# A change to a kernel

A Trainium2 kernel in raw Bass. Each change is traced through the code before it is run; then its result is given, and at the end why.

## The inputs

From the reference program:

~~~python
kernel_name = 'mk_xattn_ffn_d1_seqx_r4_1ec210'
~~~

The reference program's inputs, by name, type and shape:

~~~text
x: float32 [4, 512, 512]
ctx_512: float32 [4, 1601, 128]
L0_xattn_Wq: float32 [2048, 512]
L0_xattn_w_kc_q: float32 [16, 128, 384]
L0_xattn_w_kc_kv: float32 [16, 128, 128]
L0_xattn_W_qr: float32 [16, 384, 64]
L0_xattn_W_kr: float32 [16, 128, 64]
L0_xattn_Wo: float32 [512, 2048]
L0_ffn_router_w: float32 [512, 8]
L0_ffn_router_b: float32 [8]
L0_ffn_expert_w: float32 [8, 512, 512]
L0_ffn_expert_b: float32 [8, 512]
L0_ffn_proj_w: float32 [512, 512]
L0_ffn_proj_b: float32 [512]
L0_ffn_norm_w: float32 [512]
~~~

## The kernel

This version passes the check below. Parts that the changes do not touch are left out, as marked.

~~~python
from contextlib import ExitStack
import numpy as np
import concourse.bass as bass
from concourse import mybir
F32 = mybir.dt.float32
F32R = mybir.dt.float32r
U32 = mybir.dt.uint32
I32 = mybir.dt.int32
ACT = mybir.ActivationFunctionType
ALU = mybir.AluOpType
AX = mybir.AxisListType
P = 128
B, S, D = 4, 512, 512
L, C = 1601, 128
H, K, CQ, R = 16, 128, 384, 64
E = 8
LT = (L + P - 1) // P
LR = L - (LT - 1) * P
ST = S // P
KD = D // P
QT = CQ // P
CH = 402
CHUNKS = [(c * CH, min(CH, L + 1 - c * CH), min(CH, L - c * CH)) for c in range(4)]
GROUPS = [range(4 * g, min(4 * g + 4, LT)) for g in range(4)]
# ... lines 25 to 31 stand in the diff
         "x8": [P, 8, D]}
TILES = (2 * NT * P + E * (P - 1)) // P
TAU = TILES + 1
ROUND = 1.5 * 2.0 ** 23
SPLIT = (3, 0, 4, 1, 5, 2, 6, 7)
class Place:
    def __init__(self, h, n, b, made, p, two, fold, next_batch=None):
        self.h, self.n, self.b, self.made, self.p, self.two, self.fold, self.next_batch = h, n, b, made, p, two, fold, next_batch
    def has(self, d):
        return self.h is None or 0 <= self.h + d < H
def heads_of(eng, b, step, first=True, last=True):
    n0 = b * H
    for h in range(H + 1):
        step(Place(h, n0 + h, b, b * 28 + 2 * h, h % 2, h // 2 % 2, first, next_batch=None if last else b + 1))
def batches(eng, step):
    step(0, True, False)
    with eng.Fori(1, B - 1) as b:
        step(b, False, False)
    step(B - 1, False, True)
def build(nc, x, kv, w_first, w_keys, w_fold, router_w, router_b, expert_w, expert_b, proj_w,
          proj_b, norm_w, rope_q, rope_k, iota, out):
    with ExitStack() as ctx:
        sem = lambda name: ctx.enter_context(nc.semaphore(name))
        x1_dram = nc.dram_tensor("x1_scratch", (P, NT, D), F32).ap()
        fold_o = nc.dram_tensor("wo_scratch", (H, P, D), F32).ap()
# ... lines 57 to 72 left out
        with ExitStack() as mem:
            experts(nc, mem, sem, x1_dram, x1_stored, early, experts_in, weights_in, expert_w, proj_w, expert_b,
                    everyone(norm_w), out)
def attention(nc, mem, sem, x, kv, w_first, w_keys, w_fold, fold_o, rope_q, rope_k, x1_dram, x1_stored,
              expert_inputs):
    sb = lambda name, shape, dt=F32: mem.enter_context(nc.sbuf_tensor(name, shape, dt))
    pair = lambda name, shape: (sb(name + "_hi", shape, F32R), sb(name + "_lo", shape, F32R))
    over = lambda stack, name, shape: stack.enter_context(nc.sbuf_tensor(name, shape, F32))
    with ExitStack() as shared:
        kv_in = over(shared, "kv_in", [P, LT, C])
        trig_k = over(shared, "trig_k", [P, 2, LT, C // 2])
    xnT = pair("xnT", [P, KD, S])
    wq_hi = sb("wq_hi", [P, D], F32R)
# ... lines 86 to 93 stand in the diff
    qr_hi = sb("qr_hi", [P, QT, S], F32R)
    cos_q = sb("cos_q", [P, QT, S])
    sin_q = sb("sin_q", [P, QT, S])
    with ExitStack() as shared:
        x_next = over(shared, "x_next", [P, ST, D])
        stats = over(shared, "stats", [P, ST, 6])
        mv = over(shared, "mv", [P, ST, 2])
        var, std, rstd = (over(shared, name, [P, ST]) for name in ("var", "std", "rstd"))
    with ExitStack() as shared:
        straight = over(shared, "straight", [P, QT, S])
    qr = (qr_hi, sb("qr_lo", [P, QT, S], F32R))
# ... lines 105 to 114 stand in the diff
    qc = [qc0, pair("qc1", [P, S])]
    ctxT = pair("ctxT", [P, S])
    e32 = sb("e32", [P, LK])
    x1 = sb("x1", [P, ST, D])
    wo_in = sb("wo_in", [P, D])
    ident = sb("ident", [P, P])
    mx = sb("mx", [P, 4])
    nmax = sb("nmax", [P, 2, ST])
    sums = sb("sums", [P, 2, ST, 4])
    rsum = sb("rsum", [P, ST])
    recip = sb("recip", [P, 2, ST])
    with ExitStack() as shared:
        kv_r, kv_t = over(shared, "kv_r", [P, LT, C]), over(shared, "kv_t", [P, LT, C])
    eT = [pair(f"eT{f}", [P, LT, HW]) for f in (0, 1)]
    psum = lambda name, shape: mem.enter_context(nc.psum_tensor(name, shape, F32))
    score_bank = psum("score_bank", [P, 4, 512])
    turn_bank = [psum(f"turn_bank{i}", [P, 4, P]) for i in (0, 1)]
    ctx_bank = psum("ctx_bank", [P, S])
    item_bank = psum("item_bank", [P, 512])
# ... lines 134 to 142 left out
    ident_zero, ident_ready, pad_ready = sem("ident_zero"), sem("ident_ready"), sem("pad_ready")
# ... lines 144 to 148 left out
    wr_hi, wr_lo = sem("wr_hi"), sem("wr_lo")
# ... lines 150 to 156 left out
    qc_ready, qc_hi, qc_lo = sem("qc_ready"), sem("qc_hi"), sem("qc_lo")
    op_ready, op_done = sem("op_ready"), sem("op_done")
    f32 = lambda ap: ap.bitcast(F32)
    with nc.Block() as block:
        @block.sync
        def _(sp):
            one = lambda t, h: t[bass.ds(h, 1)].rearrange("a p n -> (a p) n")
            def load_inputs(b, first):
                if not first:
                    sp.wait_ge(qc_ready, b * H)
                sp.dma_start(x_next[:], x[bass.ds(b, 1)].rearrange("a (t p) d -> p (a t) d", p=P)).then_inc(x_in, 16)
                sp.wait_ge(pad_ready, b + 1)
                kv_b = kv[bass.ds(b, 1)]
                sp.dma_start(kv_in[:, 0:LT - 1, :], kv_b[:, 0:(LT - 1) * P].rearrange("a (t p) c -> p (a t) c", p=P)).then_inc(kv_loaded, 16)
                sp.dma_start(kv_in[0:LR, LT - 1, :], kv_b[:, (LT - 1) * P:L].rearrange("a p c -> (a p) c")).then_inc(kv_loaded, 16)
                sp.dma_start(trig_k[:], rope_k).then_inc(rotary_in, 16)
            def load_residual(b, first):
                if not first:
                    sp.wait_ge(x1_stored, b * 16)
                sp.dma_start(x1[:], x[bass.ds(b, 1)].rearrange("a (t p) d -> p (a t) d", p=P)).then_inc(x1_loaded, 16)
            def load_query(h, before):
                if before is not None:
                    sp.wait_ge(qa_ready, before)
# ... lines 180 to 186 stand in the diff
                    sp.wait_ge(wk_lo, before)
                sp.dma_start(wk_in[:], one(w_keys, h)).then_inc(wk_loaded, 16)
            def load_out(h, before):
                sp.wait_ge(wo_lo, before)
                sp.dma_start(wo_in[:], one(fold_o, h)).then_inc(wo_loaded, 16)
            def load_fold(h):
                if not (isinstance(h, int) and h == 0):
                    sp.wait_ge(made_o, h)
                sp.dma_start(fold_in[:], one(w_fold, h)).then_inc(fold_loaded, 16)
            def store_o(h):
                sp.wait_ge(copied_o, h + 1)
                sp.dma_start(one(fold_o, h), wo_in[:]).then_inc(o_stored, 16)
            def place_keys(n, two, p, i):
                lo, width, _ = CHUNKS[2 * p + i]
                a, b = (f32(t[:, lo:lo + width]) for t in kr[two])
                high, low = (f32(t[:, 0:width]) for t in new_keys)
                sp.wait_ge(kr_lo, n * 2 + (i + 5))
                sp.dma_start(a[0:R], high[0:R]).then_inc(a_placed, 16)
                sp.dma_start(a[R:P], low[0:R]).then_inc(a_placed, 16)
                sp.dma_start(b[R:P], high[R:P]).then_inc(b_placed, 16)
                sp.dma_start(b[0:R], low[R:P]).then_inc(b_placed, 16)
            def load_weights(b, first, last):
                n0 = b * H
# ... lines 210 to 235 left out
                load_residual(b, first)
                if not first:
                    sp.wait_ge(o_stored, H * 16)
                at = lambda h: lambda d: 0 <= h + d < H
                for h in range(H - 1):
                    place(h, h // 2 % 2, h % 2, at(h))
                if not last:
                    load_inputs(b + 1, False)
                place(H - 1, 1, 1, at(H - 1))
                if first:
                    store_o(H - 1)
            load_inputs(0, True)
# ... lines 248 to 258 stand in the diff
                                    pattern=[[-1, P]], channel_multiplier=1).then_inc(ident_ready, 1)
            def low(out, full, high):
                return nc.gpsimd.tensor_tensor(out, full, f32(high), ALU.subtract)
            def first_low(n):
# ... lines 263 to 270 stand in the diff
            def rope(n, m):
                pool.wait_ge(rope_mult, n * 3 + max(2, m + 1))
                nc.gpsimd.tensor_tensor(straight[:, m, :], straight[:, m, :], turned_q[:, m, :], ALU.add).then_inc(rope_sum, 1)
            def rope_low(n, m):
                pool.wait_ge(rope_hi, n * 3 + (m + 1))
                low(qr[1][:, m, :], straight[:, m, :], qr[0][:, m, :]).then_inc(rope_lo, 1)
            def head(at):
                n = at.n
                if at.has(1):
                    rotary_low(n + 1)
                if at.has(2):
                    keys_low(n + 2, at.p)
                if at.has(-1):
                    pool.wait_ge(wo_hi, n)
                    low(wo[1][:], wo_in[:], wo[0][:]).then_inc(wo_lo, 1)
# ... lines 286 to 294 left out
            def batch(b, first, last):
                n0 = b * H
# ... lines 297 to 306 left out
        def _(pe):
            def split_product(out, w, xx, first, last):
                nc.tensor.matmul(out, w[0], xx[0], start=first, stop=False)
                nc.tensor.matmul(out, w[0], xx[1], start=False, stop=False)
                return nc.tensor.matmul(out, w[1], xx[0], start=False, stop=last)
            def keys(n, p, c, bank):
# ... lines 313 to 315 left out
                split_product(bank[:, 0:width], [w[:] for w in wk[p]], [k[:, lo:lo + width] for k in kvT],
                              True, True).then_inc(kr_ready, 1)
            def keys_between(at, i):
# ... lines 319 to 321 left out
                else:
                    pe.wait_ge(rope_mult, n * 3 + 3)
                lo, width, _ = CHUNKS[2 * at.p + i]
                split_product(item_bank[:, 0:width], [w[:] for w in wk[1 - at.p]],
                              [k[:, lo:lo + width] for k in kvT], True, True).then_inc(kr_ready, 1)
            def keys_taken(at, i):
                pe.wait_ge(kr_lo, at.n * 2 + (i + 5))
            def chain_a(n):
                pe.wait_ge(wq_lo, n + 1)
                for k in range(KD):
                    w = [t[:, k * P:(k + 1) * P] for t in wq]
                    mm = split_product(item_bank[:], w, [t[:, k, :] for t in xnT], k == 0, k == KD - 1)
# ... lines 334 to 340 stand in the diff
                w = [t[:, m * P:(m + 1) * P] for t in wr]
# ... lines 342 to 357 stand in the diff
                        pe.wait_ge(a_placed, at.made * 32)
                        pe.wait_ge(b_placed, at.made * 32)
                if t > 0 or at.h != 0:
                    pe.wait_ge(exp_done, at.n * 16 + (4 * t + c - 3))
                q = [w[:, t * P:(t + 1) * P] for w in qc[at.p]]
                k = kr[at.two][at.p][:, lo:lo + width]
                nc.tensor.matmul(score_bank[:, c, 0:width], q[0], k, start=True, stop=False)
                nc.tensor.matmul(score_bank[:, c, 0:width], q[1], k, start=False, stop=True).then_inc(scores_ready, 1)
            def turn(n, h, t, g, added=None):
                if g < 3:
                    last_key = min((GROUPS[g][-1] + 1) * P, L)
                    pe.wait_ge(exp_done, n * 16 + (4 * t + -(-last_key // CH)))
# ... lines 370 to 373 left out
                for i, lt in enumerate(GROUPS[g]):
                    rows = min(P, L - lt * P)
                    mm = nc.tensor.transpose(turn_bank[g % 2][0:rows, i, :], e32[:, lt * P:lt * P + rows], ident[:])
                mm.then_inc(e_turned, 1)
# ... lines 378 to 382 left out
            def context(n, half, part, first=False):
# ... lines 384 to 389 left out
                for lt in range(LT):
                    rows = min(P, L - lt * P)
                    mm = nc.tensor.matmul(out, kvl[kp][0:rows, lt, :], eT[half][ep][0:rows, lt, :],
                                          start=(part == 0 and lt == 0), stop=(part == 2 and lt == LT - 1))
                if part == 2:
                    mm.then_inc(pv_done, 1)
            def project(at, j):
# ... lines 397 to 408 left out
                split_product(out, [t[:, j * P:(j + 1) * P] for t in ctxT], [t[:] for t in wo], True, True).then_inc(op_ready, 1)
# ... lines 410 to 497 left out
            def turn_inputs(b, first, g):
# ... lines 499 to 502 left out
                if g < 4:
                    pe.wait_ge(xn_ready, b * 4 + (g + 1))
                    for k in range(KD):
                        mm = nc.tensor.transpose(turn_bank[g % 2][:, k, :], xn[g % 2][:, k * P:(k + 1) * P], ident[:])
                else:
                    if g == 4:
                        pe.wait_ge(kv_roped, b * 2 + 2)
                    for i, lt in enumerate(GROUPS[g - 4]):
                        mm = nc.tensor.transpose(turn_bank[g % 2][:, i, :], kv_r[:, lt, :], ident[:])
                mm.then_inc(pro_turned, 1)
            def batch(b, first, last):
                n0 = b * H
# ... lines 515 to 520 left out
                turn_inputs(b, first, 5)
                chain_b(n0, 1)
                turn_inputs(b, first, 6)
                chain_b(n0, 2)
                if not first:
                    pe.wait_ge(exp_done, n0 * 16)
                pe.wait_ge(pro_lo, b * 8 + 6)
                keys(n0, 0, 0, score_bank[:, 0])
                keys(n0, 0, 1, score_bank[:, 1])
                pe.wait_ge(pro_lo, b * 8 + 7)
                keys(n0, 0, 2, score_bank[:, 2])
                turn_inputs(b, first, 7)
                chain_c(n0)
# ... lines 534 to 540 stand in the diff
            def hi(out, in_):
                return nc.scalar.activation(out, in_, ACT.Copy)
            def chain_hi(n, m):
                act.wait_ge(rope_sum, n * 3 + (m + 1))
                hi(qr[0][:, m, :], straight[:, m, :]).then_inc(rope_hi, 1)
            def turn_hi(n, h, t, g):
                act.wait_ge(e_turned, n * 16 + (4 * t + g + 1))
                half, k = t // 2, len(GROUPS[g])
                rows = P if g < 3 else LR
                if g == 0 and t % 2 == 0 and h != 0:
                    act.wait_ge(pv_done, n * 2 + (half - 1))
                hi(eT[half][0][0:rows, 4 * g:4 * g + k, (t % 2) * P:(t % 2 + 1) * P], turn_bank[g % 2][0:rows, 0:k, :]).then_inc(e_hi, 1)
            def query_weights_hi(n, first=False):
# ... lines 554 to 556 left out
                hi(wq[0][:], wq_in[:]).then_inc(wq_hi, 1)
            def key_weights_hi(n, p):
                act.wait_ge(wk_loaded, n * 16 + 16)
                hi(wk[p][0][:], wk_in[:]).then_inc(wk_hi, 1)
            def first_keys_hi(n, two, c, bank):
                act.wait_ge(kr_ready, n * 2 + (c + 1))
                lo, width, _ = CHUNKS[c]
                for p in (0, 1):
                    own = slice(p * R, (p + 1) * R)
                    hi(kr[two][p][own, lo:lo + width], bank[own, 0:width]).then_inc((first_kr_hi, kr_hi)[p], 1)
            def keys_hi(at, i):
                n = at.n
                act.wait_ge(kr_ready, n * 2 + (i + 5))
                if not (at.h == 0 and at.fold and i == 0):
                    act.wait_ge(a_placed, at.made * 32 + i * 32)
                    act.wait_ge(b_placed, at.made * 32 + i * 32)
                width = CHUNKS[2 * at.p + i][1]
                hi(new_keys[0][:, 0:width], item_bank[:, 0:width]).then_inc(kr_hi, 1)
            def rotary_weights_hi(n, first=False):
# ... lines 576 to 582 stand in the diff
                hi(ctxT[0][:, cols], ctx_bank[:, cols]).then_inc(ctx_hi, 1)
            def head(at):
                n = at.n
                here, before, after, later = at.has(0), at.has(-1), at.has(1), at.has(2)
                def turned(t, g):
                    if here:
                        turn_hi(n, at.h, t, g)
                def turned_before(g):
                    if before:
                        turn_hi(n - 1, None, ST - 1, g)
                def exps(t):
                    if here:
                        act.wait_ge(nmax_ready, n * 4 + (t + 1))
# ... lines 596 to 609 left out
                if at.h == H and at.next_batch is not None:
                    norm_root(at.next_batch)
                exps(0)
                if after:
                    act.wait_ge(qa_ready, n + 2)
                    hi(qk[0][:], item_bank[:]).then_inc(qa_hi, 1)
# ... lines 616 to 619 left out
                if before:
                    if at.fold:
                        act.wait_ge(copied_o, n)
                    else:
                        act.wait_ge(wo_loaded, n * 16 - 16 * H)
                    if at.has(-2):
                        act.wait_ge(op_ready, n * 4 - 4)
                    hi(wo[0][:], wo_in[:]).then_inc(wo_hi, 1)
# ... lines 628 to 637 left out
                if before:
                    context_hi(n - 1, 1)
                turned(1, 3)
                if after:
                    chain_hi(n + 1, 0)
                    chain_hi(n + 1, 1)
                exps(2)
                if after:
                    chain_hi(n + 1, 2)
                turned(2, 0)
                turned(2, 1)
                if later:
                    keys_hi(at, 1)
# ... lines 651 to 658 stand in the diff
                nc.scalar.activation(std[:], var[:], ACT.Sqrt).then_inc(std_ready, 1)
            def inputs_hi(b, g):
                act.wait_ge(pro_turned, b * 8 + (g + 1))
                if g < 4:
                    hi(xnT[0][:, :, g * P:(g + 1) * P], turn_bank[g % 2][:]).then_inc(pro_hi, 1)
                else:
                    lo = GROUPS[g - 4][0] * P
                    width = min(len(GROUPS[g - 4]) * P, LK - lo)
                    hi(kvT[0][:, lo:lo + width], turn_bank[g % 2][:].rearrange("p k c -> p (k c)")[:, 0:width]).then_inc(pro_hi, 1)
            def batch(b, first, last):
                n0 = b * H
                query_weights_hi(n0, first)
                if not first:
# ... lines 672 to 679 left out
                act.wait_ge(qa_ready, n0 + 1)
                hi(qk[0][:], item_bank[:]).then_inc(qa_hi, 1)
                if first:
                    rotary_weights_hi(n0, True)
                key_weights_hi(n0 + 1, 1)
                query_weights_hi(n0 + 1)
                inputs_hi(b, 4)
                inputs_hi(b, 5)
                inputs_hi(b, 6)
                chain_hi(n0, 0)
                chain_hi(n0, 1)
                for c in range(3):
                    first_keys_hi(n0, 0, c, score_bank[:, c])
# ... lines 693 to 700 stand in the diff
            norm_root(0)
            batches(act, batch)
            act.wait_ge(op_done, B * H * 4)
            act.dma_start(x1_dram[:, B * ST - ST:B * ST, :], x1[:]).then_inc(x1_stored, 16)
        @block.vector
        def _(dve):
            def low(out, full, high):
                return nc.vector.tensor_tensor(out, full, f32(high), ALU.subtract)
            def chain_rope(n, m, first=False):
                dve.wait_ge(qb_ready, n * 3 + (m + 1))
                if m == 0 and not first:
                    dve.wait_ge(qc_ready, n)
                nc.vector.tensor_tensor(straight[:, m, :], item_bank[:], cos_q[:, m, :], ALU.mult)
                if m < 2:
                    nc.vector.tensor_tensor(turned_q[:, 1 - m, :], item_bank[:], sin_q[:, m, :], ALU.mult).then_inc(rope_mult, 1)
                else:
                    nc.vector.tensor_tensor(turned_q[64:P, m, :], item_bank[0:64, :], sin_q[0:64, m, :], ALU.mult)
                    nc.vector.tensor_tensor(turned_q[0:64, m, :], item_bank[64:P, :], sin_q[64:P, m, :], ALU.mult).then_inc(rope_mult, 1)
            def turn_lo(n, t, g):
# ... lines 720 to 722 left out
                cols = slice((t % 2) * P, (t % 2 + 1) * P)
                low(eT[half][1][0:rows, 4 * g:4 * g + k, cols], turn_bank[g % 2][0:rows, 0:k, :],
                    eT[half][0][0:rows, 4 * g:4 * g + k, cols]).then_inc(e_lo, 1)
            def reciprocal(n, p):
                dve.wait_ge(exp_done, n * 16 + 16)
                nc.vector.tensor_reduce(rsum[:], sums[:, p], AX.X, ALU.add).then_inc(sum_done, 1)
                dve.wait_ge(sum_done, n + 1)
                nc.vector.reciprocal(recip[:, p], rsum[:]).then_inc(recip_done, 1)
            def first_keys_lo(n, b, two, c, bank):
                lo, width, _ = CHUNKS[c]
                for p in (0, 1):
                    own, other = slice(p * R, (p + 1) * R), slice((1 - p) * R, (2 - p) * R)
                    if p == 0:
                        dve.wait_ge(first_kr_hi, b * 4 + (c + 1))
                    else:
                        dve.wait_ge(kr_hi, n * 2 + (c + 1))
                    low(kr[two][p][other, lo:lo + width], bank[own, 0:width],
                        kr[two][p][own, lo:lo + width]).then_inc((first_kr_lo, kr_lo)[p], 1)
            def keys_lo(at, i):
                dve.wait_ge(kr_hi, at.n * 2 + (i + 5))
                width = CHUNKS[2 * at.p + i][1]
                low(new_keys[1][:, 0:width], item_bank[:, 0:width], new_keys[0][:, 0:width]).then_inc(kr_lo, 1)
            def copy_o(n):
                dve.wait_ge(made_o, n + 1)
                if not (isinstance(n, int) and n == 0):
# ... lines 748 to 753 stand in the diff
                low(ctxT[1][:, cols], ctx_bank[:, cols], ctxT[0][:, cols]).then_inc(ctx_lo, 1)
            def add_output(n, p, j, first):
                dve.wait_ge(op_ready, n * 4 + (j + 1))
                if j == 0:
                    dve.wait_ge(recip_done, n + 1)
                if not first:
                    dve.wait_ge(op_done, n * 4 + (j - 3))
                out = turn_bank[j % 2][:].rearrange("p k c -> p (k c)")
                nc.vector.scalar_tensor_tensor(x1[:, j, :], out, recip[:, p, j:j + 1], x1[:, j, :],
                                               ALU.mult, ALU.add).then_inc(op_done, 1)
            def norm_stats(b):
                dve.wait_ge(x_in, b * 16 + 16)
                for t in range(ST):
# ... lines 767 to 772 left out
                nc.vector.tensor_scalar(var[:], mv[:, :, 1], LN_EPS, None, ALU.add).then_inc(eps_added, 1)
# ... lines 774 to 784 left out
            def trig(which, lo, hi):
                return trig_k[:, which, :, lo:hi].rearrange("p t (f o) -> p t f o", o=1).broadcast_to([P, LT, hi - lo, 2])
            def rope_keys_products(b, first):
                dve.wait_ge(kv_loaded, b * 32 + 32)
                dve.wait_ge(rotary_in, b * 16 + 16)
                if not first:
                    dve.wait_ge(pv_done, b * 2 * H - 1)
# ... lines 792 to 794 left out
            def rope_keys_sums(b):
                dve.wait_ge(kv_mult, b * 3 + 3)
                nc.vector.tensor_tensor(kv_r[:, :, 0:hc], kv_r[:, :, 0:hc], kv_t[:, :, 0:hc], ALU.subtract).then_inc(kv_roped, 1)
                nc.vector.tensor_tensor(kv_r[:, :, hc:C], kv_r[:, :, hc:C], kv_t[:, :, hc:C], ALU.add).then_inc(kv_roped, 1)
            def head(at):
# ... lines 800 to 828 left out
                if at.h == H - 1 and at.next_batch is not None:
                    dve.wait_ge(qa_ready, n + 1)
                    pad_keys()
                if at.h == H and at.next_batch is not None:
# ... lines 833 to 839 left out
                if after:
                    dve.wait_ge(qa_hi, n + 2)
                    low(qk[1][:], item_bank[:], qk[0][:]).then_inc(qa_lo, 1)
# ... lines 843 to 870 left out
                        dve.wait_ge(x1_loaded, at.b * 16 + 16)
                    add_output(n - 1, 1 - at.p, 0, at.h == 1)
                    add_output(n - 1, 1 - at.p, 1, at.h == 1)
                maximum(3, 0)
                turned(2, 0)
                turned(2, 1)
                if later:
                    keys_lo(at, 1)
                maximum(3, 1)
                maximum(3, 2)
                maximum(3, 3)
                turned(2, 2)
# ... lines 883 to 890 stand in the diff
                if at.h == H - 1 and at.next_batch is not None:
                    norm_stats(at.next_batch)
            def pad_keys():
                nc.vector.tensor_tensor(kv_in[:, LT - 1, :], ident[:], ident[:], ALU.subtract).then_inc(pad_ready, 1)
            def inputs_low(b, g):
                dve.wait_ge(pro_hi, b * 8 + (g + 1))
                if g < 4:
                    low(xnT[1][:, :, g * P:(g + 1) * P], turn_bank[g % 2][:], xnT[0][:, :, g * P:(g + 1) * P]).then_inc(pro_lo, 1)
                else:
                    lo = GROUPS[g - 4][0] * P
                    width = min(len(GROUPS[g - 4]) * P, LK - lo)
                    low(kvT[1][:, lo:lo + width], turn_bank[g % 2][:].rearrange("p k c -> p (k c)")[:, 0:width],
                        kvT[0][:, lo:lo + width]).then_inc(pro_lo, 1)
            def first_rope(n, m):
                dve.wait_ge(rope_mult, n * 3 + max(2, m + 1))
                nc.vector.tensor_tensor(straight[:, m, :], straight[:, m, :], turned_q[:, m, :], ALU.add).then_inc(rope_sum, 1)
            def batch(b, first, last):
                n0 = b * H
# ... lines 909 to 916 left out
                low(qk[1][:], item_bank[:], qk[0][:]).then_inc(qa_lo, 1)
                inputs_low(b, 4)
                chain_rope(n0, 0, True)
                inputs_low(b, 5)
                chain_rope(n0, 1, True)
                first_rope(n0, 0)
                first_rope(n0, 1)
                inputs_low(b, 6)
                chain_rope(n0, 2, True)
                first_rope(n0, 2)
                for c in range(3):
                    first_keys_lo(n0, b, 0, c, score_bank[:, c])
                inputs_low(b, 7)
# ... lines 930 to 942 stand in the diff
            norm(0, 1)
            rope_keys_products(0, True)
            batches(dve, batch)
def experts(nc, mem, sem, x1_dram, x1_stored, early, experts_in, weights_in, expert_w, proj_w, expert_b, norm_w, out):
    sb = lambda name, shape, dt=F32: mem.enter_context(nc.sbuf_tensor(name, shape, dt))
    pair = lambda name, shape: (sb(name + "_hi", shape, F32R), sb(name + "_lo", shape, F32R))
    over = lambda stack, name, shape, dt=F32: stack.enter_context(nc.sbuf_tensor(name, shape, dt))
    z_dram = nc.dram_tensor("z_scratch", (NT * P, D), F32).ap()
    h_dram = nc.dram_tensor("h_scratch", (TILES * P, D), F32).ap()
    ew_lo = sb("ew_lo", [P, E * KD, D], F32R)
    for name, shape in list(EARLY.items())[1:-1]:
        sb("kept_" + name, shape)
# ... lines 955 to 978 left out
    zT = [pair(f"zT{p}", [P, KD, P]) for p in (0, 1)]
# ... lines 980 to 986 left out
    ident, earlier, ones = sb("ident2", [P, P]), sb("earlier", [P, P]), sb("ones", [P, P])
# ... lines 988 to 1000 left out
    psum = lambda name, shape: mem.enter_context(nc.psum_tensor(name, shape, F32))
# ... lines 1002 to 1026 left out
    with nc.Block() as block:
        @block.sync
        def _(sp):
            sp.wait_ge(x1_stored, 16 * B)
# ... lines 1031 to 1081 left out
        def _(pool):
# ... lines 1083 to 1091 left out
            def plus(n):
                pool.wait_ge(s[f"z_back{n % 2}"], 16 * (n // 2 + 1))
                nc.gpsimd.tensor_tensor(z_plus[n % 2][:], z_plus[n % 2][:], pb[:], ALU.add).then_inc(s["plus_ready"], 1)
            def weights_low(e):
                pool.wait_ge(s["w_hi"], SPLIT.index(e) + 1)
                hi, lo = split_weights(e)
                nc.gpsimd.tensor_tensor(lo, whole_weights(e), f32(hi), ALU.subtract).then_inc(s["w_lo_pool"], 1)
# ... lines 1099 to 1101 left out
            def gather(t):
                if t >= 4:
                    pool.wait_ge(s["t_turned"], t - 3)
                nc.gpsimd.indirect_dma_start(zin[t % 4][:], None, z_dram, bass.IndirectOffsetOnAxis(ap=token_of[:, t:t + 1], axis=0)
# ... lines 1106 to 1114 left out
            def fetch(n):
                if n >= 5:
                    pool.wait_ge(s["c_turned"], n - 4)
                for k in (0, 1):
                    nc.gpsimd.indirect_dma_start(rows[n % 5][k][:], None, h_dram,
                                                 bass.IndirectOffsetOnAxis(ap=place_of[:, k * NT + n:k * NT + n + 1], axis=0)
                                                 ).then_inc(s[f"rows_in{n % 5}"], 16)
            def residual(n):
                pool.wait_ge(s["fin_ready"], n + 1)
                pool.wait_ge(s[f"res_in{n % 3}"], 32 * (n // 3 + 1))
                nc.gpsimd.tensor_tensor(x_res[n % 3][:], y[n % 2][:], x_res[n % 3][:], ALU.add).then_inc(s["pool_out"], 1)
# ... lines 1126 to 1136 left out
        def _(pe):
            def split_product(out_ap, w, xx, first, last):
                nc.tensor.matmul(out_ap, w[0], xx[0], start=first, stop=False)
                nc.tensor.matmul(out_ap, w[0], xx[1], start=False, stop=False)
                return nc.tensor.matmul(out_ap, w[1], xx[0], start=False, stop=last)
            def turn(bank, src, done):
                for k in range(KD):
                    mm = nc.tensor.transpose(bank[:, k, :], src[:, k * P:(k + 1) * P], ident[:])
                mm.then_inc(done, 1)
            def over_width(bank, w, x_of, done):
                for k in range(KD):
                    mm = split_product(bank, [t[:, k, :] for t in w], x_of(k), k == 0, k == KD - 1)
                mm.then_inc(done, 1)
# ... lines 1150 to 1154 left out
            def route(n):
                pe.wait_ge(s["z_lo"], n + 1)
                hi, lo = zT[n % 2]
                for k in range(KD):
                    nc.tensor.matmul(logit_bank[:, n, :], hi[:, k, :], rw[:, k].rearrange("p a e -> p (a e)"),
                                     start=k == 0, stop=False)
                    mm = nc.tensor.matmul(logit_bank[:, n, 0:E], lo[:, k, :], rw[:, k, 0, :],
                                          start=False, stop=k == KD - 1)
                mm.then_inc(s["routed"], 1)
# ... lines 1164 to 1174 left out
            for c in range(2 * NT // 4):
                pe.wait_ge(s["here_ready"], c + 1)
                for i in range(4):
                    j = 4 * c + i
                    mm = nc.tensor.matmul(token_bank, here[c % 2][:, i, :], token[:, j // NT, j % NT, :],
                                          start=j == 0, stop=j == 2 * NT - 1)
                mm.then_inc(s["here_used"], 1)
# ... lines 1182 to 1186 left out
            def hidden(t):
# ... lines 1188 to 1191 left out
                own = [w[:].rearrange("p (e k) d -> p e k d", e=E)[:, bass.ds(e, 1)].rearrange("p a k d -> p (a k) d") for w in ew]
                over_width(hid_bank[t % 4][:], zT[t % 2], lambda k: [w[:, k, :] for w in own], s["hid_ready"])
# ... lines 1194 to 1219 left out
        def _(act):
            def hi(out_ap, in_):
                return nc.scalar.activation(out_ap, in_, ACT.Copy)
            def z_root(g):
                act.wait_ge(s["z_var"], g + 1)
                four = slice(4 * g, 4 * g + 4)
# ... lines 1226 to 1230 left out
            def z_high(n):
# ... lines 1232 to 1234 left out
                hi(zT[n % 2][0][:], z_bank[n % 2][:]).then_inc(s["z_hi"], 1)
            def weights_high(e):
                act.wait_ge(weights_in[e], 16)
                hi(split_weights(e)[0], whole_weights(e)).then_inc(s["w_hi"], 1)
            act.wait_ge(experts_in, EARLY_DMAS)
            hi(rw[:, :, 0, :], rw_in[:]).then_inc(s["rw_hi"], 1)
# ... lines 1241 to 1256 left out
            def rows_high(t):
# ... lines 1258 to 1260 left out
                hi(zT[t % 2][0][:], z_bank[t % 2][:]).then_inc(s["t_hi"], 1)
# ... lines 1262 to 1265 left out
            for t in range(TILES + 1):
# ... lines 1267 to 1270 left out
                if t == 2:
                    act.wait_ge(s["pw_in"], 16)
                    hi(pw[0][:], pw_in[:]).then_inc(s["pw_hi"], 1)
# ... lines 1274 to 1276 left out
            def comb_high(n):
# ... lines 1278 to 1280 left out
                hi(zT[n % 2][0][:], z_bank[n % 2][:]).then_inc(s["c_hi"], 1)
# ... lines 1282 to 1301 left out
        def _(dve):
            def low(out_ap, full, high):
                return nc.vector.tensor_tensor(out_ap, full, f32(high), ALU.subtract)
# ... lines 1305 to 1309 left out
            def z_stats(g):
# ... lines 1311 to 1321 left out
                four = slice(4 * g, 4 * g + 4)
                nc.vector.tensor_scalar(var[:, four], mv[:, four, 1], LN_EPS, None, ALU.add).then_inc(s["z_var"], 1)
            def z_scale(g):
                four = slice(4 * g, 4 * g + 4)
# ... lines 1326 to 1328 left out
            def z_low(n):
                dve.wait_ge(s["z_hi"], n + 1)
                low(zT[n % 2][1][:], z_bank[n % 2][:], zT[n % 2][0][:]).then_inc(s["z_lo"], 1)
            def weights_low(e):
                dve.wait_ge(s["w_hi"], SPLIT.index(e) + 1)
                low(split_weights(e)[1], whole_weights(e), split_weights(e)[0]).then_inc(s["w_lo_dve"], 1)
            dve.wait_ge(s["rw_hi"], 1)
            low(rw[:, :, 1, :], rw_in[:], rw[:, :, 0, :]).then_inc(s["rw_lo"], 1)
            nc.vector.tensor_scalar(rev[:], iota[:, 0:E], -1.0, float(E), ALU.mult, ALU.add)
# ... lines 1338 to 1357 left out
            step(nc.vector.tensor_tensor(logits[:], logit_bank[:, :, E:2 * E], by_expert(rb[:], NT), ALU.add))
            step(nc.vector.tensor_tensor(logits[:], logit_bank[:, :, 0:E], logits[:], ALU.add))
            choose(0, logits, top1)
            step(nc.vector.scalar_tensor_tensor(rest[:], hot[:, 0].rearrange("p e n -> p n e"), -3e38, logits[:], ALU.mult, ALU.add))
            choose(1, rest, top2)
            nc.vector.tensor_tensor(whole(either), hot[:, 0].rearrange("p e n -> p (e n)"), hot[:, 1].rearrange("p e n -> p (e n)"), ALU.add).then_inc(s["chosen"], 1)
# ... lines 1364 to 1366 left out
            step(nc.vector.tensor_tensor_scan(whole(reach), whole(chain), total_bank, 0.0, ALU.mult, ALU.add))
            step(nc.vector.tensor_scalar(share[:], reach[:, :, NT - 1], 1.0 / P, None, ALU.mult))
            step(nc.vector.tensor_tensor(over_tile[:], by_row(share[:], NT), by_expert(iota[:, 0:NT], E), ALU.is_gt))
            step(nc.vector.tensor_reduce(tiles_of[:], over_tile[:], AX.X, ALU.add))
            step(nc.vector.tensor_tensor_scan(first_tile[:], ones[:, 0:E], tiles_of[:], 0.0, ALU.mult, ALU.add))
            step(nc.vector.tensor_tensor(first_tile[:], first_tile[:], tiles_of[:], ALU.subtract))
            step(nc.vector.tensor_tensor(whole(offset), whole(reach), total_bank, ALU.subtract))
            step(nc.vector.tensor_tensor(whole(offset), whole(offset), before_bank, ALU.add))
            step(nc.vector.scalar_tensor_tensor(offset[:], by_row(first_tile[:], NT), float(P), offset[:], ALU.mult, ALU.add))
            for k in (0, 1):
                step(nc.vector.tensor_tensor(placed[:, k], hot[:, k], offset[:], ALU.mult))
            step(nc.vector.tensor_reduce(pos[:].rearrange("p (k n) -> p k n", k=2), placed[:].rearrange("p k e n -> p k n e"), AX.X, ALU.add))
            step(nc.vector.tensor_scalar(tile_of[:], pos[:], 1.0 / P, -(P - 1.0) / (2 * P), ALU.mult, ALU.add))
            step(nc.vector.tensor_scalar(tile_of[:], tile_of[:], ROUND, None, ALU.add))
            step(nc.vector.tensor_scalar(tile_of[:], tile_of[:], ROUND, None, ALU.subtract))
            step(nc.vector.scalar_tensor_tensor(lane_of[:], tile_of[:], -float(P), pos[:], ALU.mult, ALU.add))
# ... lines 1383 to 1396 left out
            step(nc.vector.tensor_reduce(tile_sum[:], below[:], AX.X, ALU.add))
            nc.vector.tensor_scalar(expert_of[:], tile_sum[:], -1.0, None, ALU.add).then_inc(s["tiles_ready"], 1)
            nc.vector.tensor_copy(place_of[:], pos[:]).then_inc(s["places_ready"], 1)
            dve.wait_ge(s["ratio_ready"], 1)
            step(nc.vector.tensor_scalar(den[:], ratio[:], 1.0, None, ALU.add))
            step(nc.vector.reciprocal(w1[:], den[:]))
            nc.vector.tensor_tensor(w2[:], ratio[:], w1[:], ALU.mult).then_inc(s["weights_ready"], 1)
            def rows_low(t):
                dve.wait_ge(s["t_hi"], t + 1)
                low(zT[t % 2][1][:], z_bank[t % 2][:], zT[t % 2][0][:]).then_inc(s["t_lo"], 1)
            def bias(t):
# ... lines 1408 to 1411 left out
                nc.vector.tensor_tensor(h[t % 3][:], hid_bank[t % 4][:], eb[:, bass.ds(e, 1), :].rearrange("p a d -> p (a d)"),
                                        ALU.add).then_inc(s["hid_added"], 1)
            dve.wait_ge(s["tiles_ready"], 1)
            rows_low(0)
            for t in range(TILES + 1):
# ... lines 1417 to 1422 left out
                if t == 4:
                    dve.wait_ge(s["pw_hi"], 1)
                    low(pw[1][:], pw_in[:], pw[0][:]).then_inc(s["pw_lo"], 1)
            def combine(n):
                dve.wait_ge(s["scaled"], n + 1)
                nc.vector.scalar_tensor_tensor(rows[n % 5][0][:], rows[n % 5][1][:], w2[:, n:n + 1], rows[n % 5][0][:],
                                               ALU.mult, ALU.add).then_inc(s["comb_ready"], 1)
            def comb_low(n):
                dve.wait_ge(s["c_hi"], n + 1)
                low(zT[n % 2][1][:], z_bank[n % 2][:], zT[n % 2][0][:]).then_inc(s["c_lo"], 1)
            def add_residual(n):
# ... lines 1434 to 1438 left out
                nc.vector.tensor_tensor(y[n % 2][:], hid_bank[n % 2][:], z_plus[n % 3][:], ALU.add).then_inc(s["y_ready"], 1)
            def mean_square(n):
                dve.wait_ge(s["squared"], n + 1)
                nc.vector.tensor_scalar(ms[:, n:n + 1], ss[:, n:n + 1], 1.0 / D, RMS_EPS, ALU.mult, ALU.add).then_inc(s["ms_ready"], 1)
            def finish(n):
# ... lines 1444 to 1446 left out
                if n % 3 == 2:
                    dve.wait_ge(s["fin_ready"], n + 1)
                    dve.wait_ge(s[f"res_in{n % 3}"], 32 * (n // 3 + 1))
                    nc.vector.tensor_tensor(x_res[n % 3][:], y[n % 2][:], x_res[n % 3][:], ALU.add).then_inc(s["dve_out"], 1)
# ... lines 1451 to 1458 left out
                    comb_low(n + 1)
                if n >= 1:
                    mean_square(n - 1)
                if n + 2 < NT:
                    combine(n + 2)
                if n >= 1:
                    finish(n - 1)
def _rope(length, dim):
    inv = np.float32(1.0) / np.float32(10000.0) ** (np.arange(0, dim, 2, dtype=np.float32) / np.float32(dim))
    f = np.arange(length, dtype=np.float32)[:, None] * inv[None, :].astype(np.float32)
    return np.repeat(np.sin(f), 2, axis=-1), np.repeat(np.cos(f), 2, axis=-1)
def _layout(inputs):
# ... lines 1471 to 1478 stand in the diff
    w_first = np.concatenate([wq, a["L0_xattn_w_kc_q"][:, :, order], qr], axis=2)
    wo = a["L0_xattn_Wo"].reshape(D, H, K).transpose(1, 2, 0)
    w_fold = np.concatenate([a["L0_xattn_w_kc_kv"], wo], axis=2)
    sin, cos = _rope(S, CQ)
    pack = lambda t: t.T.reshape(QT, P, S).transpose(1, 0, 2)
    partner = np.r_[192:320, 0:128, 320:384, 128:192]
    sign = np.r_[np.ones(128), -np.ones(128), np.ones(64), -np.ones(64)].astype(np.float32)
    rope_q = np.stack([pack(cos[:, order]), pack(sin[:, partner] * sign)])
    sin, cos = _rope(L, C)
    pad = lambda t: np.concatenate([t, np.zeros((LT * P - L, C // 2), np.float32)]).reshape(LT, P, C // 2).transpose(1, 0, 2)
    rope_k = np.stack([pad(cos[:, ::2]), pad(sin[:, ::2])], axis=1)
    ew = a["L0_ffn_expert_w"].reshape(E, KD, P, D).transpose(0, 2, 1, 3)
    pw = a["L0_ffn_proj_w"].reshape(KD, P, D).transpose(1, 0, 2)
    rw = a["L0_ffn_router_w"].reshape(KD, P, E).transpose(1, 0, 2)
    iota = np.concatenate([np.broadcast_to(np.arange(P), (P, P)), np.arange(NT * P).reshape(NT, P).T], axis=1).astype(np.float32)
    return {"x": a["x"], "kv": a["ctx_512"], "w_first": w_first, "w_keys": w_keys, "w_fold": w_fold,
            "router_w": rw, "router_b": a["L0_ffn_router_b"], "expert_w": ew, "expert_b": a["L0_ffn_expert_b"],
            "proj_w": pw, "proj_b": a["L0_ffn_proj_b"], "norm_w": a["L0_ffn_norm_w"],
            "rope_q": rope_q.astype(np.float32), "rope_k": rope_k.astype(np.float32), "iota": iota}
def kernel(**inputs):
# ... lines 1499 to 1501 left out
    arrays = {f"in_{k}": np.ascontiguousarray(v) for k, v in _layout(inputs).items()}
    args = [nc.dram_tensor(k, v.shape, mybir.dt.from_np(v.dtype), kind="ExternalInput").ap()
            for k, v in arrays.items()]
    args.append(nc.dram_tensor("out_dram", (B, S, D), F32, kind="ExternalOutput").ap())
    build(nc, *args)
    return _run(nc, [arrays], core_ids=[0]).results[0]["out_dram"]
~~~

## The check

Each version is built for the chip and then run in the instruction-level simulator with its race detector on. The run must end, and the outputs must be finite and agree with the reference within bounds. A version can fail by a data race, a semaphore race, a deadlock, NaN or inf, wrong values, a read of memory that it has not written, or a refusal by the build. The simulator fills memory that was never written with NaN and refuses most reads of bytes that still belong to an earlier tile. The race detector takes semaphore waits and drains, with what follows from them, as order. Queue order serves between TensorE's matmuls and transposes, except in the row-tile case below; on another engine it does not order a compute instruction's write after an earlier compute instruction's read, whatever the distance. It also counts as data races, when nothing orders them, two engines on one PSUM bank and 32-partition quadrant, reads included; two matmuls from different row tiles of one tiling mode into one bank and quadrant; and two Pool instructions in which different Q7 cores both read or both write the same 16 partitions, the cores being counted from each operand's start partition. A wait on an engine's compute instruction covers its earlier compute instructions. Most reads of SBUF or PSUM bytes last written under another tensor's name are refused, padding included.

## Change 1, to the kernel above

~~~diff
--- before.py
+++ after.py
@@ -25,7 +25,7 @@
 HW = S // 2
 NT = B * ST
 LN_EPS, RMS_EPS = 1e-5, 1e-6
-WK = D + 2 * CQ
+WK = D + CQ + QT * R
 LK = L + 1
 OUT_STAGE = (2, 2, 3, 3)
 EARLY = {"ew": [P, E * KD, D], "pb": [P, D], "rw_in": [P, KD, E], "rb": [P, E], "iota": [P, P], "ids": [P, NT],
@@ -86,8 +86,10 @@
     with ExitStack() as shared:
         wq_in = over(shared, "wq_in", [P, D])
     wq = (wq_hi, sb("wq_lo", [P, D], F32R))
-    wr = pair("wr", [P, 2 * CQ])
-    wr_in = sb("wr_in", [P, 2 * CQ])
+    wr = pair("wr", [P, CQ])
+    wc = sb("wc", [P, QT, 2, R], F32R)
+    wr_in = sb("wr_in", [P, CQ + QT * R])
+    wc_in = wr_in[:, CQ:].rearrange("p (m r) -> p m r", r=R)
     wk = [pair(f"wk{p}", [P, C]) for p in (0, 1)]
     wk_in = sb("wk_in", [P, C])
     qk = pair("qk", [P, S])
@@ -105,10 +107,12 @@
     turned_q = sb("turned_q", [P, QT, S])
     kvT = pair("kvT", [P, LK])
     fold_in = sb("fold_in", [P, C + D])
+    qc_lo0 = sb("qc0_lo", [P, S], F32R)
     with ExitStack() as shared:
         xn = [over(shared, f"xn{p}", [P, D]) for p in (0, 1)]
-    qc0 = pair("qc0", [P, S])
+    qc0 = sb("qc0_hi", [P, S], F32R), qc_lo0
     new_keys = pair("new_keys", [P, CH])
+    q_rest = sb("q_rest", [P, S])
     kvl = pair("kvl", [P, LT, C])
     kr = [[sb(f"kr{two}_{p}", [P, LK], F32R) for p in (0, 1)] for two in (0, 1)]
     wo = pair("wo", [P, D])
@@ -180,7 +184,7 @@
                 sp.dma_start(wq_in[:], one(w_first, h)[:, 0:D]).then_inc(wq_loaded, 16)
             def load_rotary(h, before):
                 if before is not None:
-                    sp.wait_ge(wr_lo, before)
+                    sp.wait_ge(wr_lo, 2 * before)
                 sp.dma_start(wr_in[:], one(w_first, h)[:, D:WK]).then_inc(wr_loaded, 16)
             def load_keys(h, before):
                 if before is not None:
@@ -248,11 +252,15 @@
             sp.dma_start(cos_q[:], rope_q[0]).then_inc(tables_in, 16)
             sp.dma_start(sin_q[:], rope_q[1]).then_inc(tables_in, 16)
             batches(sp, load_weights)
-            sp.wait_ge(qc_lo, B * H)
+            sp.wait_ge(qc_lo, B * H * 2)
             for place, src, arrived in expert_inputs:
                 sp.dma_start(place, src).then_inc(arrived, 16)
         @block.gpsimd
         def _(pool):
+            nc.gpsimd.memset(f32(qc[0][1][R:P]), 0.0).then_inc(ident_ready, 1)
+            pool.wait_ge(ident_ready, 1)
+            nc.gpsimd.memset(f32(qc[1][1][0:R]), 0.0).then_inc(ident_ready, 1)
+            pool.wait_ge(ident_ready, 2)
             nc.gpsimd.memset(ident[:], 0.0).then_inc(ident_zero, 1)
             pool.wait_ge(ident_zero, 1)
             nc.gpsimd.affine_select(out=ident[:], in_=ident[:], compare_op=ALU.not_equal, fill=1.0, base=0,
@@ -263,8 +271,10 @@
                 pool.wait_ge(wq_hi, n + 1)
                 low(wq[1][:], wq_in[:], wq[0][:]).then_inc(wq_lo, 1)
             def rotary_low(n):
-                pool.wait_ge(wr_hi, n + 1)
-                low(wr[1][:], wr_in[:], wr[0][:]).then_inc(wr_lo, 1)
+                pool.wait_ge(wr_hi, n * 2 + 1)
+                low(wr[1][:], wr_in[:, 0:CQ], wr[0][:]).then_inc(wr_lo, 1)
+                pool.wait_ge(wr_hi, n * 2 + 2)
+                low(wc[:, :, 1, :], wc_in, wc[:, :, 0, :]).then_inc(wr_lo, 1)
             def keys_low(n, p):
                 pool.wait_ge(wk_hi, n + 1)
                 low(wk[p][1][:], wk_in[:], wk[p][0][:]).then_inc(wk_lo, 1)
@@ -334,7 +344,7 @@
                 mm.then_inc(qa_ready, 1)
             def chain_b(n, m):
                 if m == 0:
-                    pe.wait_ge(wr_lo, n + 1)
+                    pe.wait_ge(wr_lo, n * 2 + 1)
                     pe.wait_ge(qa_lo, n + 1)
                 else:
                     pe.wait_ge(rope_mult, n * 3 + m)
@@ -342,16 +352,19 @@
                 split_product(item_bank[:], w, [t[:] for t in qk], True, True).then_inc(qb_ready, 1)
             def chain_c(n):
                 pe.wait_ge(rope_mult, n * 3 + 3)
+                pe.wait_ge(wr_lo, n * 2 + 2)
                 for m in range(QT):
                     if m != 1:
                         pe.wait_ge(rope_lo, n * 3 + max(2, m + 1))
-                    w = [t[:, CQ + m * P:CQ + (m + 1) * P] for t in wr]
-                    mm = split_product(item_bank[:], w, [t[:, m, :] for t in qr], m == 0, m == QT - 1)
+                    w = wc[:, m].rearrange("p a r -> p (a r)")
+                    nc.tensor.matmul(item_bank[:], w, qr[0][:, m, :], start=m == 0, stop=False)
+                    mm = nc.tensor.matmul(item_bank[:], w, qr[1][:, m, :], start=False, stop=m == QT - 1)
                 mm.then_inc(qc_ready, 1)
             def scores(at, t, c):
                 lo, width, _ = CHUNKS[c]
                 if t == 0 and c == 0:
-                    pe.wait_ge(qc_lo, at.n + 1)
+                    pe.wait_ge(qc_hi, at.n * 2 + 2)
+                    pe.wait_ge(qc_lo, at.n * 2 + 2)
                     if at.h == 0:
                         pe.wait_ge(kr_lo, at.n * 2 + 4)
                     elif at.p == 0:
@@ -534,7 +547,7 @@
                 pe.wait_ge(pro_lo, b * 8 + 8)
                 keys(n0, 0, 3, score_bank[:, 3])
                 heads_of(pe, b, head, first, last)
-            pe.wait_ge(ident_ready, 1)
+            pe.wait_ge(ident_ready, 3)
             batches(pe, batch)
         @block.scalar
         def _(act):
@@ -576,7 +589,13 @@
                 act.wait_ge(wr_loaded, n * 16 + 16)
                 if not first:
                     act.wait_ge(qc_ready, n)
-                hi(wr[0][:], wr_in[:]).then_inc(wr_hi, 1)
+                hi(wr[0][:], wr_in[:, 0:CQ]).then_inc(wr_hi, 1)
+                hi(wc[:, :, 0, :], wc_in).then_inc(wr_hi, 1)
+            def queries_hi(n, p):
+                act.wait_ge(qc_ready, n + 1)
+                hi(qc[p][0][0:R], item_bank[0:R]).then_inc(qc_hi, 1)
+                act.wait_ge(qc_hi, n * 2 + 1)
+                hi(qc[p][0][R:P], f32(qc[p][0][0:R])).then_inc(qc_hi, 1)
             def context_hi(n, half):
                 act.wait_ge(pv_done, n * 2 + (half + 1))
                 cols = slice(half * HW, (half + 1) * HW)
@@ -651,8 +670,7 @@
                 turned(2, 2)
                 turned(2, 3)
                 if after:
-                    act.wait_ge(qc_ready, n + 2)
-                    hi(qc[1 - at.p][0][:], item_bank[:]).then_inc(qc_hi, 1)
+                    queries_hi(n + 1, 1 - at.p)
                 exps(3)
             def norm_root(b):
                 act.wait_ge(eps_added, b + 1)
@@ -693,8 +711,7 @@
                 inputs_hi(b, 7)
                 chain_hi(n0, 2)
                 hi(kvl[0][:], kv_r[:]).then_inc(kv_hi, 1)
-                act.wait_ge(qc_ready, n0 + 1)
-                hi(qc[0][0][:], item_bank[:]).then_inc(qc_hi, 1)
+                queries_hi(n0, 0)
                 first_keys_hi(n0, 0, 3, score_bank[:, 3])
                 act.wait_ge(kv_lo, b + 1)
                 heads_of(act, b, head, first, last)
@@ -748,6 +765,12 @@
                     dve.wait_ge(wo_lo, n)
                     dve.wait_ge(o_stored, n * 16)
                 nc.vector.tensor_copy(wo_in[:], turn_bank[1][:].rearrange("p k c -> p (k c)")).then_inc(copied_o, 1)
+            def queries_lo(n, p):
+                own = slice(p * R, (p + 1) * R)
+                dve.wait_ge(qc_hi, n * 2 + 1)
+                low(q_rest[R:P], item_bank[0:R], qc[p][0][0:R]).then_inc(qc_lo, 1)
+                dve.wait_ge(qc_lo, n * 2 + 1)
+                nc.vector.tensor_tensor(qc[p][1][own], item_bank[R:P], q_rest[R:P], ALU.add).then_inc(qc_lo, 1)
             def context_lo(n, half):
                 dve.wait_ge(ctx_hi, n * 2 + (half + 1))
                 cols = slice(half * HW, (half + 1) * HW)
@@ -883,8 +906,7 @@
                 turned(2, 3)
                 shift(3)
                 if after:
-                    dve.wait_ge(qc_hi, n + 2)
-                    low(qc[1 - at.p][1][:], item_bank[:], qc[1 - at.p][0][:]).then_inc(qc_lo, 1)
+                    queries_lo(n + 1, 1 - at.p)
                 if before:
                     add_output(n - 1, 1 - at.p, 2, at.h == 1)
                     add_output(n - 1, 1 - at.p, 3, at.h == 1)
@@ -930,13 +952,12 @@
                 dve.wait_ge(rope_hi, n0 * 3 + 3)
                 dve.wait_ge(rope_lo, n0 * 3 + 2)
                 low(qr[1][:, 2, :], straight[:, 2, :], qr[0][:, 2, :]).then_inc(rope_lo, 1)
-                dve.wait_ge(qc_hi, n0 + 1)
-                low(qc[0][1][:], item_bank[:], qc[0][0][:]).then_inc(qc_lo, 1)
+                queries_lo(n0, 0)
                 first_keys_lo(n0, b, 0, 3, score_bank[:, 3])
                 dve.wait_ge(kv_hi, b + 1)
                 low(kvl[1][:], kv_r[:], kvl[0][:]).then_inc(kv_lo, 1)
                 heads_of(dve, b, head, first, last)
-            dve.wait_ge(ident_ready, 1)
+            dve.wait_ge(ident_ready, 3)
             pad_keys()
             norm_stats(0)
             norm(0, 0)
@@ -1471,8 +1492,7 @@
     a = {k: np.asarray(v) for k, v in inputs.items()}
     order = np.r_[0:128, 192:320, 128:192, 320:384]
     wq = a["L0_xattn_Wq"].reshape(H, K, KD, P).transpose(0, 3, 2, 1).reshape(H, P, D)
-    twice = lambda w: np.concatenate([w, w], axis=-1)
-    qr = twice(a["L0_xattn_W_qr"][:, order, :]).reshape(H, QT, P, 2 * R).transpose(0, 2, 1, 3).reshape(H, P, CQ)
+    qr = a["L0_xattn_W_qr"][:, order, :].reshape(H, QT, P, R).transpose(0, 2, 1, 3).reshape(H, P, QT * R)
     kr = a["L0_xattn_W_kr"]
     of = np.r_[0, np.arange(1, H) + np.arange(1, H) % 2, 0][:H] % H
     w_keys = np.concatenate([kr[of], kr[of + 1]], axis=2)
~~~

### Trace

1. The hunks in order.
 - `WK`: 1280 becomes 512+384+192 = 1088.
 - `wr` pair shrinks to [P,384]. New `wc` is [P,3,2,64] F32R, `wr_in` is [P,576], and `wc_in` is a view of its last 192 columns.
 - `qc0_lo` moves ahead of the `xn` overlay. `qc0_hi` stays behind it, and `q_rest` [P,512] is new.
 - `load_rotary` waits `wr_lo` at 2*before. The SP tail waits `qc_lo` at 128.
 - Pool: two memsets on halves of the `qc` lows, through `ident_ready`; PE and DVE then wait for 3.
 - `rotary_low`: two subtractions and two `wr_lo` increments per head.
 - `chain_b`, `chain_c`, `scores`: new wait counts; `chain_c` runs two matmuls per `m` from `wc`.
 - `rotary_weights_hi` writes twice. `queries_hi` and `queries_lo` replace the old split.
 - `_layout`: `qr` is no longer doubled.

2. Shapes. `qr` becomes (H, P, QT*R) = (16,128,192). `w_first` has 512+384+192 = 1088 columns, which is `WK`. The slice `[:, D:WK]` is 576 wide, the width of `wr_in`. `wc[:, :, 0, :]` and `wc_in` are both [P,3,64]. `wc[:, m]` rearranged is [P,128]: columns 0-63 high, 64-127 low. `twice` has no printed use left. The shapes agree.

3. Arithmetic. `item_bank` rows 0-63 hold Whi·(qr_hi+qr_lo), rows 64-127 hold Wlo·(qr_hi+qr_lo); their sum is the query. `queries_hi` rounds the top half into `qc[p][0][0:R]` and copies it to `[R:P]`. `queries_lo` puts top minus high in `q_rest[R:P]`, then adds `item_bank[R:P]` into `qc[p][1][own]`.
 Does `own` meet the high keys? `first_keys_hi` writes the high key at `own = slice(p * R, (p + 1) * R)` and `first_keys_lo` the low key in the other half. `place_keys` agrees: `a[0:R]` and `b[R:P]` get high. Thus qhi·khi + qhi·klo + qlo·khi remain, provided the other half of `qc[p][1]` is zero. The memsets zero `qc[0][1][R:P]` and `qc[1][1][0:R]`, exactly those halves. Only the tiny qlo·klo term is dropped.

4. Do the zeros survive? `qc0_lo` is allocated before `xn` opens, so `xn` cannot lie over it; `qc1` is allocated after the overlay has closed, and its bytes follow `wo`. Later writes touch only `own`. PE waits `ident_ready` 3 before any batch. The zeros last.

5. Pool memsets. The first starts at partition 64, so cores 0-3 write 64-127; the `ident` memset writes those partitions with cores 4-7. The Trainium skill's GPSIMD page warns that consecutive Pool instructions are no barrier between cores. `pool.wait_ge(ident_ready, 1)` and `pool.wait_ge(ident_ready, 2)` stand between them, and `affine_select` brings the count to 3. No increment can meet another's wait. Closed.

6. What lies under `xn` now? `xn` is two blocks of 2048 bytes. `qc0_hi` takes the first, and `new_keys` (1608 bytes each before padding) starts on `xn1`. This overlap is new: before, `qc0` alone covered both. Can a norm write to `xn1` hit live `new_keys`? Keys are made at heads 0..13, 28 chunks per batch. At head 14 PE waits `a_placed` and `b_placed` at `made * 32`, with made = 28 per batch, so all DMA reads of `new_keys` have landed before head 14's scores. The call sites of norm for the next batch are left out; `norm_stats` for the next batch is printed at the end of head 15, and norm needs its `eps_added`. By then DVE has consumed score maxima of head 15, which follow that PE wait. The DVE read in `keys_lo` closes by the same path: `kr_lo` to SP, to `a_placed`, to PE.
 In the other direction, PE reads `xn1` in `turn_inputs` g=1,3, before it issues any `keys_between` of the batch; `keys_hi` waits `kr_ready`, which covers those transposes. Reads of `new_keys` take just the width written (402, or 396), so no foreign bytes are read. Closed.

7. The SP tail loads expert inputs over dead attention bytes. Assuming the early tiles start at the same base (the lines are left out), they total 65536+2048+128+32+512+64+16384 = 84704 bytes. Attention now runs to fold_in's end near 80192, `qc0_lo` to 82240, `qc0_hi` to 84288, then `new_keys`. So `x8` reaches `new_keys_hi` but not `q_rest`. `new_keys` is dead after head 13 by step 6. `qc0` is last read by head 14's scores, and head 15's `queries_lo` follows that head's `shift(3)` on DVE, hence its last maxima. `qc_lo` 128 is the second increment of n=63, so both halves are in. Closed.

8. Counts of `wr_hi` and `wr_lo`. Head 0: Act raises `wr_hi` to 1, 2; Pool waits 1, 2 and raises `wr_lo` to 1, 2; `chain_b` waits 1, `chain_c` waits 2. Head 20: waits 41 and 42. Head 63: 127 and 128. `load_rotary` at `2 * before` covers both subtractions, and each followed an Act read through `wr_hi`. Act's overwrite of `wr` and `wc` waits `qc_ready` n, after PE's last reads. One incrementing engine each in the printed lines. Closed.

9. Counts of `qc_hi` and `qc_lo`. For n: Act waits `qc_ready` n+1, raises `qc_hi` to 2n+1, waits for it, then copies to 2n+2. DVE waits 2n+1, raises `qc_lo` to 2n+1, waits, then 2n+2. PE waits 2n+2 on both before scores. Neither engine waits on the other in a circle.
 Act's second instruction reads SBUF only, so DVE does not meet Act in `item_bank`; the first Act read has completed by `qc_hi` 2n+1. Does PE rewrite `item_bank` before DVE's second read? The `qc_lo` wait at 2n+2 in `scores` stands where the old one stood, though the head's order is left out. In the batch prologue only `keys(n0, 0, 3, score_bank[:, 3])` follows `chain_c`, in another bank.

10. Reuse. `q_rest` rewritten for n+1: the read for n raised `qc_lo` to 2n+2, PE waited, then issued `chain_c(n+1)`, whose `qc_ready` leads through Act's `qc_hi` to DVE. `qc[p][0]` is rewritten two heads later; PE's wait on `qc_hi` 2n+2 also covers Act's own read in the second copy. Ordered.

11. Legality. Each DVE op has one PSUM and one SBUF input; the Trainium skill's PSUM page allows one PSUM input. Output halves start at 0 or 64, as `first_keys_lo` does. ScalarE copying from partitions 0-63 to 64-127 is 64 lanes at a quadrant start; the skill names no bar. Space: wr shrinks 2304 bytes, `q_rest` adds 2048, and the `xn` area moves without growth. `2 * before` puts the number on the left of a possible register expression; its support is not shown.

12. No fault found. The riskiest access is `new_keys` now under `xn1`, closed by PE's `a_placed` and `b_placed` waits at `made * 32`, followed by `kr_ready` in the next batch. Residual risk is in the left-out head order and the builder. The forecast is a pass.

Verdict before the run: it passes the check (chance of passing: 83 in 100).

### Result

The version passed the check. It also gave the right result on a Trainium2 chip.

## Why change 1 passed

A near version failed with a data race:

~~~text
PsumBankConflict: PSUM bank conflict (core 0): DVE READ(item_bank) and the earlier Activation READ(item_bank) both use PSUM bank 7, partitions 0-31, and nothing orders them: the earlier instruction is Activation instruction #28 and engine DVE is only synchronized with Activation instructions through #27.
Prior Instruction I-17283 : ACT Activation out=[dt.float32r@qc0_hi_set+32768:[[512, 64], [1, 512]]] in=[dt.float32@item_bank_set:[[512, 64], [1, 512]], 0, 1, 0] func=ActivationFunctionType.Copy  update:S[qc_hi]++1
[cut]
~~~

From that version to this one:

~~~diff
--- before.py
+++ after.py
@@ -595,5 +595,6 @@
                 act.wait_ge(qc_ready, n + 1)
                 hi(qc[p][0][0:R], item_bank[0:R]).then_inc(qc_hi, 1)
-                hi(qc[p][0][R:P], item_bank[0:R]).then_inc(qc_hi, 1)
+                act.wait_ge(qc_hi, n * 2 + 1)
+                hi(qc[p][0][R:P], f32(qc[p][0][0:R])).then_inc(qc_hi, 1)
             def context_hi(n, half):
                 act.wait_ge(pv_done, n * 2 + (half + 1))
~~~

The easiest place to break was `queries_hi` beside `queries_lo`. DVE waits only for `qc_hi` at `n * 2 + 1`, Act's first copy, and then reads `item_bank[0:R]`.

In the near version, Act's second instruction read `item_bank[0:R]` as well, and its increment was not the one DVE waits for. The message names that Act read: output `qc0_hi_set+32768` is 64 rows of 512 elements, so it starts at partition 64, the `[R:P]` copy. It is Activation #28, and DVE is synchronized only through #27. The DVE read of partitions 0-31 is likely `low(q_rest[R:P], item_bank[0:R], ...)`, since the second DVE operation reads rows 64-127 of the bank.

Here the second copy reads `f32(qc[p][0][0:R])`, which is in SBUF. `queries_hi` then has one read of the bank, and `qc_hi` at `n * 2 + 1` covers it. The added `act.wait_ge(qc_hi, n * 2 + 1)` orders the copy after the write of its source. The diff changes both together, so a version without that wait is not run.

The rule comes from the check: two engines on one PSUM bank and 32-partition quadrant race, reads included. The Trainium skill's PSUM page also says that colliding reads raise `PSUM_COLLISION`. The near version on a chip: not run.

The trace in hindsight. The forecast was right. Step 9 decided it: "Act's second instruction reads SBUF only, so DVE does not meet Act in `item_bank`". That is what the near run shows, although step 12 ranked `new_keys` under `xn1` as riskier.

Step 11's "wr shrinks 2304 bytes" is false of `wr`: the pair goes from 6144 to 3072 bytes. 2304 is the net of `wr` (-3072), `wr_in` (-768) and `wc` (+1536).

Steps 6, 9 and 10 lean on the left-out norm call sites and PE head order; step 7 assumes the base of the early tiles. The pass settles `2 * before` and the ScalarE copy across partition halves as accepted by the build, and shows no race reported over the moved overlays.

To carry over. When one PSUM read is split into two instructions, with another engine released after the first, check that the second no longer reads that bank and quadrant, or that the other engine waits for it too. If it reads the first one's SBUF output instead, check the wait between them.
